# A change to a kernel

A Trainium2 kernel in raw Bass. Each change is traced through the code before it is run; then its result is given, and at the end why.

## The inputs

The reference program's inputs, by name, type and shape:

~~~text
x: float32 [16, 56, 512]
ctx_4096: float32 [16, 1500, 512]
L0_attn_norm_w: float32 [512]
L0_attn_in_proj_w: float32 [18560, 512]
L0_attn_conv_w: float32 [10240, 4]
L0_attn_conv_b: float32 [10240]
L0_attn_dt_bias: float32 [128]
L0_attn_A_log: float32 [128]
L0_attn_Dp: float32 [128]
L0_attn_gnorm_w: float32 [8192]
L0_attn_out_proj_w: float32 [512, 8192]
L0_ffn_W_base: float32 [512, 512]
L0_ffn_b_base: float32 [512]
L0_ffn_W_router: float32 [8, 512]
L0_ffn_lora_A: float32 [8, 16, 512]
L0_ffn_lora_B: float32 [8, 512, 16]
~~~

## The kernel

This version passes the check below. Parts that the changes do not touch are left out, as marked.

~~~python
import concourse.bass as bass
from concourse import mybir
from contextlib import ExitStack
f32 = mybir.dt.float32
f32r = mybir.dt.float32r
ALU = mybir.AluOpType
ACT = mybir.ActivationFunctionType
AX = mybir.AxisListType
P = 128
SEQS, LEN, DM = 16, 56, 512
TOK = SEQS * LEN
PAD = 64
PAIRS = SEQS // 2
HALF = TOK // 2
KT = DM // P
TT = TOK // P
# ... lines 17 to 38 left out
def layer_kernel(nc, A):
    ctx = ExitStack()
    with ctx:
        def sb(name, shape, dt=f32, stack=ctx):
            return stack.enter_context(nc.sbuf_tensor(name, shape, dt))
        def pb(name, shape):
            return ctx.enter_context(nc.psum_tensor(name, shape, f32))
        def sem(name):
            return ctx.enter_context(nc.semaphore(name))
        acc = sb("acc", [P, TT, DM])
        ident = sb("ident", [P, P])
# ... lines 50 to 83 left out
        causal_hi = sb("causal_hi", [P, LEN], f32, mix)
        wo_hi = sb("wo_hi", [P, 4, DM], f32r, mix)
        wo_lo = sb("wo_lo", [P, 4, DM], f32r, mix)
        y_hi = sb("y_hi", [P, 4, TOK], f32r, mix)
        y_lo = sb("y_lo", [P, 4, TOK], f32r, mix)
        part = sb("part", [P, TT, DM], f32, mix)
        gnorm = sb("gnorm", [P, GROUPS * CT], f32, mix)
        norm_w = sb("norm_w", [P, KT], f32, mix)
# ... lines 92 to 103 left out
        ssq = sb("ssq", [P, TT], f32, mix)
        spare = part[:].rearrange("p t d -> p (t d)")
        cs_all, dt_all = spare[:, 0:SEQS * PAD], spare[:, SEQS * PAD:2 * SEQS * PAD]
        mix.close()
# ... lines 108 to 125 stand in the diff
            nmax=1, esum=1, rsum=1, mv2=2, var2=1, rstd2=1, mv3=2, var3=1, rstd3=1,
            lg=8, nlm=1, le=8, lsum=1, lr=1, pr=8, v1=1, k1=8, km1=1, oh1=8, p2=8, v2=1, k2=8, km2=1,
            sel=8, top=8, tsum=1, tr=1, wgt=8, st2=6, st3=6)
        smalls = sb("smalls", [P, sum(widths.values())], f32, att)
        S, at = {}, 0
        for n, k in widths.items():
            S[n], at = smalls[:, at:at + k], at + k
        att.close()
        bank = pb("bank", [P, 8, 512])
# ... lines 135 to 138 left out
        turn = bank[:, 4, :]
        pv = bank[:, 5, :]
        ffn = bank[:, 6, :]
        misc = bank[:, 7, :]
        cs_dram = nc.dram_tensor("cs_scratch", (2, HEADS, PAIRS, LEN), f32).ap()
        names = """params_loaded dtw_loaded consts_set pool_step sqs_done ms0_set r0_set h_scaled
            hT_done h_evac_hi h_evac_lo dtw_hi dtw_lo dt_proj dt_act dt_dve cs_stored cst_done cst_evac
# ... lines 146 to 152 stand in the diff
            hw_done hw_tr hw_evac ffn_done ffn_read var3_done rstd3_done out_ready dstep""".split()
        s = {n: sem(n) for n in names}
        w_loaded = [sem(f"w_loaded{i}") for i in range(3)]
        wo_loaded = [sem(f"wo_loaded{i}") for i in range(2)]
# ... lines 157 to 163 stand in the diff
                if per * g + k > 0:
                    eng.wait_ge(semaphore, per * g + k)
            else:
                eng.wait_ge(semaphore, g * per + k)
# ... lines 168 to 175 left out
        def bank_seqs(t):
            return t.rearrange("p h (b i) -> p (h b) i", i=PAD)[:, :, 0:LEN]
        def every_other(ap, b):
            return ap.rearrange("p (q b) i -> p b q i", b=2)[:, b]
        def real(ap):
            return ap.rearrange("p (b i) -> p b i", b=SEQS)[:, :, 0:LEN]
# ... lines 182 to 186 left out
        LAST = GROUPS - 1
        last_bank = (0, 1, 2, 3, 6, 7, 5)
        def wait_unit(eng, unit):
            eng.wait_ge(unit_loaded[slot_of(unit)], 32 * (unit // RING + 1) + 16 * (unit // KR == PAIRS - 1))
# ... lines 191 to 197 stand in the diff
        block = ctx.enter_context(nc.Block())
        def over_groups(eng, body):
            for g in range(GROUPS):
                body(g)
        @block.sync
        def _(sp):
            x = A["x"].rearrange("(t p) d -> p t d", p=P)
            for i, (lo, hi) in enumerate(((0, 2), (2, 4), (4, TT))):
                sp.dma_start(part[:, lo:hi, :], x[:, lo:hi, :]).then_inc(x_loaded[i], 16)
            sp.dma_start(wo_raw[:, 0, :], A["w_dt"]).then_inc(s["dtw_loaded"], 16)
            for dst, src in ((norm_w[:], A["norm_w"]), (dt_bias[:], A["dt_bias"]), (a_log[:], A["a_log"]),
                             (conv_w[:], A["conv_w"].rearrange("p (t k) -> p t k", k=TAPS)),
                             (conv_b[:], A["conv_b"]), (gnorm[:], A["gnorm"]),
                             (skip[0:HD, :], A["skip"][0:1, :].broadcast_to([HD, GROUPS * CT])),
                             (skip[HD:P, :], A["skip"][1:2, :].broadcast_to([HD, GROUPS * CT]))):
                sp.dma_start(dst, src).then_inc(s["params_loaded"], 16)
            def load_w(g, idx):
                if not w_exists(g, idx):
                    return
                wait(sp, s["w_low"], WT, g, idx - 2)
                sp.dma_start(w_raw[:, idx % 3, :], A["w_in"][g * WT + idx, :, :]
                             ).then_inc(w_loaded[idx % 3], 16)
            def load_wo(g, c):
                if not within(g, c):
                    return
                wait(sp, s["wo_low"], CT, g, c - 1)
                if isinstance(g, int) and g == 0 and c == 0:
                    sp.wait_ge(s["dtw_lo"], 1)
                sp.dma_start(wo_raw[:, c % 2, :], A["w_out"][g * CT + c, :, :]).then_inc(wo_loaded[c % 2], 16)
            def load_cs(g, c):
                if not within(g, c):
                    return
                wait(sp, s["m_done"], CT, g, c - 3)
                for half in range(2):
                    src = cs_dram[half, bass.ds(g * 16 + 2 * c, 2), :, :].rearrange("h p i -> (h p i)")
                    sp.dma_start(decay[PAD * half:PAD * half + LEN, c % 4, :],
                                 src.unsqueeze(0).broadcast_to([LEN, TOK])).then_inc(cs_loaded[c % 4], 16)
            for idx in range(2):
                load_w(0, idx)
            sp.dma_start(acc[:], x).then_inc(s["residual_loaded"], 16)
            for idx in range(2, 8):
                load_w(0, idx)
            sp.wait_ge(s["cs_all_set"], 1)
# ... lines 241 to 244 left out
            sp.wait_ge(s["cs_stored"], 32)
            sp.wait_ge(s["zeroed"], 1)
            for c in range(3):
                load_cs(0, c)
            def group(g):
                for st in range(CT):
# ... lines 251 to 257 left out
                    if g == LAST and st == CT - 1:
                        sp.wait_ge(s["cb_done"], GROUPS)
                        sp.wait_ge(s["d_done"], GROUPS * CT)
                        sp.wait_ge(s["m_done"], GROUPS * CT - 2)
                        load_unit(0)
                    load_wo(g, st)
            rows = A["context"].rearrange("s p n -> (s p) n")
            def load_unit(unit):
                r, slot = unit % KR, slot_of(unit)
                for q in range(2):
                    first = (2 * (unit // KR) + q) * KP
                    spans = ((0, P),) if first + P <= SEQS * KP else ((0, 112), (112, KP))
                    for lo, hi in spans:
                        sp.dma_start(piece(unit)[lo:hi, q, :],
                                     rows[first + lo:first + hi, r * UNIT:(r + 1) * UNIT]
                                     ).then_inc(unit_loaded[slot], 16)
            over_groups(sp, group)
            sp.wait_ge(s["silu_done"], GROUPS * 10)
            sp.wait_ge(s["m_done"], GROUPS * CT)
            load_unit(1)
            sp.wait_ge(s["yres_done"], GROUPS * CT)
            load_unit(2)
            sp.wait_ge(s["outb_done"], GROUPS * TT)
            for unit in range(KR, RING):
# ... lines 282 to 288 stand in the diff
                sp.dma_start(dst, src).then_inc(s["ffn_loaded"], 16)
            for u in range(PAIRS):
                if 1 <= u < PAIRS - 1:
                    for r in range(KR):
# ... lines 293 to 299 stand in the diff
            g_ = nc.gpsimd
            g_.memset(ones[:], 1.0)
            g_.memset(epsc[:], -0.5)
            g_.memset(ident[:], 0.0).then_inc(s["pool_step"], 1)
            g_.memset(causal[:], 1.0)
            g_.memset(causal_hi[:], 1.0).then_inc(s["pool_step"], 1)
            pool.wait_ge(s["pool_step"], 2)
            g_.affine_select(out=ident[:], in_=ident[:], compare_op=ALU.not_equal, fill=1.0, base=0,
                             pattern=[[-1, P]], channel_multiplier=1)
            for mask, base in ((causal, 0), (causal_hi, PAD)):
                last = g_.affine_select(out=mask[:], in_=mask[:], compare_op=ALU.is_ge, fill=0.0, base=base,
                                        pattern=[[1, LEN]], channel_multiplier=-1)
            last.then_inc(s["consts_set"], 1)
            g_.memset(spread[:], 0.0).then_inc(s["pool_step"], 1)
            pool.wait_ge(s["consts_set"], 1)
            pool.wait_ge(s["pool_step"], 3)
            for q in range(2):
                last = g_.tensor_copy(spread[:, PAD * q:PAD * q + LEN], ident[:, LEN * q:LEN * (q + 1)])
            last.then_inc(s["spread_set"], 1)
            g_.memset(decay[:].rearrange("p a n -> p (a n)"), 0.0)
            g_.memset(bmat[:], 0.0)
            for e in range(EXP):
                g_.memset(order[:, e:e + 1], float(EXP - e))
            g_.memset(cmat[:], 0.0).then_inc(s["zeroed"], 1)
            for i, (lo, hi) in enumerate(((0, 4), (4, TT))):
                pool.wait_ge(s["ms0_set"], i + 1)
                g_.tensor_tensor(r0[:, lo:hi], ms0[:, lo:hi], epsc[:, lo:hi], ALU.pow).then_inc(s["r0_set"], 1)
            def split_low(g, idx):
# ... lines 328 to 332 left out
                g_.tensor_tensor(w_lo[:, slot, :], w_raw[:, slot, :], w_hi[:, slot, :].bitcast(f32),
                                 ALU.subtract).then_inc(s["w_low"], 1)
            pool.wait_ge(s["h_scaled"], TT)
            pool.wait_ge(s["dtw_hi"], 1)
            g_.tensor_tensor(wo_lo[:, 0, :], wo_raw[:, 0, :], wo_hi[:, 0, :].bitcast(f32),
                             ALU.subtract).then_inc(s["dtw_lo"], 1)
# ... lines 339 to 341 left out
            g_.tensor_tensor(acc[:], acc[:], acc[:], ALU.add).then_inc(s["residual_set"], 1)
            def y_low(g, c):
# ... lines 344 to 346 left out
                g_.tensor_tensor(y_lo[:, c % 4, :], yg[:, c % 2, :], y_hi[:, c % 4, :].bitcast(f32),
                                 ALU.subtract).then_inc(s["y_low"], 1)
            def add_squares(g, c):
# ... lines 350 to 352 left out
                g_.tensor_tensor(out=sqsum[:], in0=sq[:], in1=sqsum[:], op=ALU.add).then_inc(s["sqsum_done"], 1)
            def group_rms(g):
                wait(pool, s["ms_done"], 1, g, 0)
                g_.tensor_tensor(rg[:], ms[:], epsc[:], ALU.pow).then_inc(s["rg_done"], 1)
# ... lines 357 to 371 left out
            def ln1_scale(t):
                pool.wait_ge(s["ln1_var"], 2 * t + 2)
                g_.tensor_tensor(rstd1[:, t:t + 1], var1[:, t:t + 1], epsc[:, 0:1], ALU.pow).then_inc(s["ln1_pool"], 1)
                pool.wait_ge(s["ln1_pool"], t + 1)
                g_.tensor_tensor(shift1[:, t:t + 1], nmean1[:, t:t + 1], rstd1[:, t:t + 1],
                                 ALU.mult).then_inc(s["ln1_rstd"], 1)
            ln1_scale(0)
            pool.wait_ge(s["p_done"], GROUPS * CT)
            pool.wait_ge(s["m_done"], GROUPS * CT)
# ... lines 381 to 388 stand in the diff
                    at, end = lo + LEN * q, lo + LEN * (q + 1)
# ... lines 390 to 403 stand in the diff
            load_x1(1)
            def rstd2(u):
                pool.wait_ge(s["var2_done"], u + 1)
                g_.tensor_tensor(S["rstd2"], S["var2"], epsc[:, 0:1], ALU.pow).then_inc(s["rstd2_done"], 1)
            def rstd3(u):
# ... lines 409 to 431 stand in the diff
            pool.wait_ge(s["last_stored"], 32)
        @block.scalar
        def _(act):
            a = nc.scalar.activation
            for t in range(TT):
# ... lines 437 to 439 left out
                a(sq[:, 0:DM], part[:, t, :], ACT.Square, accum_out=ssq0[:, t:t + 1]).then_inc(s["sqs_done"], 1)
            act.wait_ge(s["params_loaded"], 16 * 8)
            act.wait_ge(s["dtw_loaded"], 16)
            a(wo_hi[:, 0, :], wo_raw[:, 0, :], ACT.Copy).then_inc(s["dtw_hi"], 1)
            def split_high(g, idx):
# ... lines 445 to 448 left out
                a(w_hi[:, idx % 3, :], w_raw[:, idx % 3, :], ACT.Copy).then_inc(s["w_high"], 1)
            split_high(0, 0)
            split_high(0, 1)
            for r, n in ((0, 4), (1, 3)):
                for k in range(KT):
                    i = 2 * k + r
                    act.wait_ge(s["hT_done"], KT * r + k + 1)
                    a(h_hi[:, k, r * 512:r * 512 + n * P], [proj[0], proj[1], yt, ob][i // 2][:, i % 2, 0:n * P],
                      ACT.Copy, scale=norm_w[:, k:k + 1]).then_inc(s["h_evac_hi"], 1)
            act.wait_ge(s["dt_proj"], 1)
            a(seqs(yg[:, 0, :]), bank_seqs(proj[1]), ACT.Identity,
              bias=dt_bias[:, 0:1]).then_inc(s["dt_act"], 1)
# ... lines 461 to 466 left out
            a(yg[:, 1, :], yg[:, 1, :], ACT.Ln, bias=1.0).then_inc(s["dt_act"], 1)
            def dt_token_major(i):
                act.wait_ge(s["cst_done"], i + 1)
                dst = (cs_j if i < 2 else dt_j)[:, 4 * (i % 2):4 * (i % 2) + 4, :]
                a(dst, bank[:, (4, 5, 7, 6)[i], :].rearrange("p (q h) -> p q h", q=4),
                  ACT.Copy).then_inc(s["cst_evac"], 1)
# ... lines 473 to 477 left out
            def silu(g, m, dst):
# ... lines 479 to 481 left out
                a(real(dst), seqs(conv[:, m % 2, :]), ACT.Silu).then_inc(s["silu_done"], 1)
# ... lines 483 to 491 left out
            def y_high(g, c):
# ... lines 493 to 496 left out
                a(y_hi[:, c % 4, :], yg[:, c % 2, :], ACT.Copy).then_inc(s["y_high"], 1)
# ... lines 498 to 506 left out
            def wo_high(g, c):
# ... lines 508 to 511 left out
                a(wo_hi[:, c % 4, :], wo_raw[:, c % 2, :], ACT.Copy,
                  scale=gnorm[:, bass.ds(g * CT + c, 1)]).then_inc(s["wo_high"], 1)
# ... lines 514 to 522 left out
            def group(g, steps=CT):
                live = has_group(g)
                first = isinstance(g, int) and g == 0
                for st in range(steps):
# ... lines 527 to 539 left out
                    if live:
# ... lines 541 to 555 left out
                        if first and st == 0:
                            act.wait_ge(s["dt_dve"], 5)
                            a(real(cs_all), seqs(sq[:]), ACT.Copy).then_inc(s["cs_all_set"], 1)
# ... lines 559 to 578 left out
                        if st == 5:
                            if first:
                                act.wait_ge(s["cs_stored"], 32)
                            for t in range(TT):
                                wait(act, s["outa_done"], TT, g, t + 1)
                                wait(act, s["sum_done"], TT, g, 0)
                                a(part[:, t, :], ob[:, t % 2, :], ACT.Copy).then_inc(s["outa_evac"], 1)
# ... lines 586 to 596 left out
            def queries(u):
                act.wait_ge(s["q_tr"], u + 1)
                act.wait_ge(s["s_mm"], 2 * u)
                src = turn.rearrange("p (k t) -> p k t", k=KT)
                for c in range(4):
                    for row in range(4):
                        last = a(qT[SQ * row:SQ * (row + 1), :, c, :], src[SQ * c:SQ * (c + 1)], ACT.Copy)
                last.then_inc(s["q_set"], 1)
            def first_queries():
                act.wait_ge(s["q_tr"], 1)
# ... lines 607 to 609 left out
                src = turn.rearrange("p (k t) -> p k t", k=KT)
                for half in range(2):
                    ks = slice(2 * half, 2 * half + 2)
                    for c in range(4):
                        for row in range(4):
                            last = a(qT[SQ * row:SQ * (row + 1), ks, c, :], src[SQ * c:SQ * (c + 1), ks], ACT.Copy)
                        if half == 0 or c < 3:
                            last.then_inc(s["q0_part"], 1)
                last.then_inc(s["q_set"], 1)
            def router_exp(u):
                act.wait_ge(s["lg_done"], u + 1)
# ... lines 621 to 627 stand in the diff
                at_least(act, s["z2_done"], u)
                a(probs[:].rearrange("p j (a i) -> p a j i", i=SQ), scores.rearrange("p a (j i) -> p a j i", i=SQ),
                  ACT.Exp, bias=S["nmax"], accum_out=S["esum"]).then_inc(s["exps_done"], 1)
            def probs_evac(u, r):
                act.wait_ge(s["pT_tr"], KR * u + r + 1)
                at_least(act, s["v_mm"], KR * (u - 1) + r + 1)
                a(probsT[:, KB * r:KB * (r + 1), :], bank[:, r, :].rearrange("p (j t) -> p j t", j=KB),
                  ACT.Copy).then_inc(s["pT_evac12"], 1)
# ... lines 636 to 638 left out
            for u in range(PAIRS):
                if u >= 1:
                    x2_evac(u - 1)
                probs_exp(u)
                if u >= 1:
                    router_exp(u - 1)
                probs_evac(u, 1)
                probs_evac(u, 2)
                if u + 1 < PAIRS:
# ... lines 648 to 657 stand in the diff
            v = nc.vector
            v.memset(hid[:].rearrange("p a n -> p (a n)"), 0.0)
            keep = sqsum[:]
            v.memset(keep, 1.0).then_inc(s["dt_dve"], 1)
            dve.wait_ge(s["dt_dve"], 1)
            v.memset(keep.rearrange("p (b i) -> p b i", i=LEN)[:, :, 0:1], 0.0)
            dve.wait_ge(s["zeroed"], 1)
            v.tensor_reduce(own[:], ident[:].rearrange("p (i a) -> p a i", a=SUB), AX.X, ALU.add)
            v.tensor_copy(causal[PAD:P, :], causal_hi[PAD:P, :]).then_inc(s["dstep"], 1)
            dve.wait_ge(s["dstep"], 1)
            for i, (lo, hi) in enumerate(((0, 4), (4, TT))):
                dve.wait_ge(s["sqs_done"], hi)
                v.tensor_scalar(ms0[:, lo:hi], ssq0[:, lo:hi], 1.0 / DM, RMS_EPS, ALU.mult,
                                ALU.add).then_inc(s["ms0_set"], 1)
# ... lines 672 to 675 left out
            for r, n in ((0, 4), (1, 3)):
                for k in range(KT):
                    i = 2 * k + r
                    dve.wait_ge(s["h_evac_hi"], KT * r + k + 1)
                    v.scalar_tensor_tensor(out=h_lo[:, k, r * 512:r * 512 + n * P],
# ... lines 681 to 683 left out
                                           op0=ALU.mult, op1=ALU.subtract).then_inc(s["h_evac_lo"], 1)
            dve.wait_ge(s["hT_done"], 8)
            v.memset(spare[:, 0:2 * SEQS * PAD], 0.0).then_inc(s["dt_dve"], 1)
            dve.wait_ge(s["dt_act"], 5)
            dve.wait_ge(s["dt_dve"], 2)
            v.scalar_tensor_tensor(out=real(dt_all), in0=seqs(yg[:, 0, :]), scalar=0.0,
                                   in1=seqs(yg[:, 1, :]), op0=ALU.max, op1=ALU.add).then_inc(s["dt_dve"], 1)
# ... lines 691 to 693 left out
            def running_sum():
                dve.wait_ge(s["dt_dve"], 4)
                v.tensor_tensor_scan(sq[:], keep, yg[:, 0, :], 0.0, ALU.mult, ALU.add).then_inc(s["dt_dve"], 1)
            def taps(g, idx, col, m):
                dst, src = seqs(conv[:, m % 2, :]), bank_seqs(proj[idx % 2])
                for sh in range(1, TAPS):
# ... lines 700 to 703 left out
                    v.scalar_tensor_tensor(out=dst[:, :, sh:LEN], in0=src[:, :, 0:LEN - sh],
                                           scalar=conv_w[:, bass.ds(col, 1), TAPS - 1 - sh],
                                           in1=dst[:, :, sh:LEN], op0=ALU.mult,
                                           op1=ALU.add).then_inc(s["conv_tap"], 1)
# ... lines 708 to 727 left out
            def wo_low(g, c):
                if not within(g, c):
                    return
                wait(dve, s["wo_high"], CT, g, c + 1)
                v.scalar_tensor_tensor(out=wo_lo[:, c % 4, :], in0=wo_raw[:, c % 2, :],
                                       scalar=gnorm[:, bass.ds(g * CT + c, 1)],
                                       in1=wo_hi[:, c % 4, :].bitcast(f32), op0=ALU.mult,
                                       op1=ALU.subtract).then_inc(s["wo_low"], 1)
# ... lines 736 to 747 left out
            def differences(g, c):
# ... lines 749 to 752 left out
                v.tensor_tensor(t, t, bc(cs_j[:, :, bass.ds(g * 16 + 2 * c, 2)].rearrange("p q h -> p h q"), 3, LEN),
                                ALU.subtract).then_inc(s["d_done"], 1)
# ... lines 755 to 768 left out
            def group_squares(g):
# ... lines 770 to 774 left out
                v.tensor_reduce(ssq[:], picked[:], AX.X, ALU.add).then_inc(s["ss_summed"], 1)
                wait(dve, s["ss_summed"], 1, g, 0)
                v.tensor_scalar(ms[:], ssq[:], 1.0 / (CT * P), RMS_EPS, ALU.mult, ALU.add).then_inc(s["ms_done"], 1)
            def add_output(g, t):
# ... lines 779 to 784 left out
                v.tensor_tensor(part[:, t, :], ob[:, (t + 1) % 2, :], part[:, t, :],
                                ALU.add).then_inc(s["psum_added"], 1)
                wait(dve, s["psum_added"], TT, g, t - TT + 1)
                v.scalar_tensor_tensor(out=acc[:, t, :], in0=part[:, t, :], scalar=rg[:, t:t + 1],
                                       in1=acc[:, t, :], op0=ALU.mult, op1=ALU.add).then_inc(s["sum_done"], 1)
            def last_halves(t):
# ... lines 791 to 793 left out
                v.tensor_tensor(part[:, t, :], bank[:, last_bank[t], :], part[:, t, :],
                                ALU.add).then_inc(s["psum_added"], 1)
            def last_sum(t):
                dve.wait_ge(s["psum_added"], LAST * TT + t + 1)
                dve.wait_ge(s["rg_done"], GROUPS)
                v.scalar_tensor_tensor(out=acc[:, t, :], in0=part[:, t, :], scalar=rg[:, t:t + 1],
                                       in1=acc[:, t, :], op0=ALU.mult, op1=ALU.add).then_inc(s["sum_done"], 1)
# ... lines 801 to 811 left out
            def norm1_stats(t):
                dve.wait_ge(s["sum_done"], (GROUPS - 1) * TT + t + 1)
                v.bn_stats(stats[:], acc[:, t, :]).then_inc(s["ln1_step"], 1)
# ... lines 815 to 817 left out
                v.tensor_scalar(var1[:, t:t + 1], mv1[:, t, 1:2], LN_EPS, None, ALU.add).then_inc(s["ln1_var"], 1)
# ... lines 819 to 865 left out
            v.tensor_tensor(y_lo[:, 3, :], yg[:, 1, :], y_hi[:, 3, :].bitcast(f32),
                            ALU.subtract).then_inc(s["y_low_last"], 1)
# ... lines 868 to 887 left out
            def link(ins):
                ins.then_inc(s["dstep"], 1)
                steps[0] += 1
                dve.wait_ge(s["dstep"], steps[0])
            def score_max(u):
                dve.wait_ge(s["s_mm"], 2 * (u + 1))
                at_least(dve, s["exps_done"], u)
                v.tensor_reduce(S["nmax"], scores, AX.XY, ALU.max, negate=True).then_inc(s["nmax_done"], 1)
            def probs_evac(u):
                dve.wait_ge(s["pT_tr"], KR * u + 1)
                at_least(dve, s["v_mm"], KR * (u - 1) + 1)
                v.tensor_copy(probsT[:, 0:KB, :], bank[:, 0, :].rearrange("p (j t) -> p j t", j=KB)
                              ).then_inc(s["pT_evac0"], 1)
            def norm2_sum(u):
# ... lines 902 to 909 stand in the diff
                link(v.bn_stats(S["st2"], x2[:, u % 2, :]))
                link(v.bn_aggr(S["mv2"], S["st2"]))
                v.tensor_scalar(S["var2"], S["mv2"][:, 1:2], LN_EPS, None, ALU.add).then_inc(s["var2_done"], 1)
            def norm2_apply(u):
# ... lines 914 to 919 stand in the diff
                v.tensor_reduce(S["nlm"], S["lg"], AX.X, ALU.max, negate=True).then_inc(s["lg_done"], 1)
            def route(u):
                dve.wait_ge(s["le_done"], u + 1)
                link(v.reciprocal(S["lr"], S["lsum"]))
                link(v.tensor_scalar(S["pr"], S["le"], S["lr"], None, ALU.mult))
                link(v.tensor_reduce(S["v1"], S["pr"], AX.X, ALU.max))
                link(v.scalar_tensor_tensor(out=S["k1"], in0=S["pr"], scalar=S["v1"], in1=order[:],
                                            op0=ALU.is_equal, op1=ALU.mult))
                link(v.tensor_reduce(S["km1"], S["k1"], AX.X, ALU.max))
                link(v.tensor_scalar(S["oh1"], order[:], S["km1"], None, ALU.is_equal))
                link(v.scalar_tensor_tensor(out=S["p2"], in0=S["oh1"], scalar=-4.0, in1=S["pr"], op0=ALU.mult,
                                            op1=ALU.add))
                link(v.tensor_reduce(S["v2"], S["p2"], AX.X, ALU.max))
                link(v.scalar_tensor_tensor(out=S["k2"], in0=S["p2"], scalar=S["v2"], in1=order[:],
                                            op0=ALU.is_equal, op1=ALU.mult))
                link(v.tensor_reduce(S["km2"], S["k2"], AX.X, ALU.max))
                link(v.scalar_tensor_tensor(out=S["sel"], in0=order[:], scalar=S["km2"], in1=S["oh1"],
                                            op0=ALU.is_equal, op1=ALU.add))
                link(v.tensor_tensor(S["top"], S["sel"], S["pr"], ALU.mult))
                link(v.tensor_reduce(S["tsum"], S["top"], AX.X, ALU.add))
                link(v.reciprocal(S["tr"], S["tsum"]))
                link(v.tensor_scalar(S["wgt"], S["top"], S["tr"], LORA_SCALE, ALU.mult, ALU.mult))
                v.tensor_tensor(hw.rearrange("p (e r) -> p e r", r=RANK),
                                misc[:, 0:P].rearrange("p (e r) -> p e r", r=RANK), bc(S["wgt"], 2, RANK),
                                ALU.mult).then_inc(s["hw_done"], 1)
            def hw_evac(u):
                dve.wait_ge(s["hw_tr"], u + 1)
                v.tensor_copy(hwT, misc[:, 0:P]).then_inc(s["hw_evac"], 1)
# ... lines 948 to 962 stand in the diff
                if u >= 1:
                    norm2_stats(u - 1)
                if 2 <= u < PAIRS:
                    norm3_sum(u - 2)
# ... lines 967 to 969 left out
                    norm3_sum(u - 2)
                if u >= 2:
                    norm3_stats(u - 2)
                    norm3_apply(u - 2)
# ... lines 974 to 979 stand in the diff
                    route_logits(u - 1)
                if following:
                    keys_part(u + 1, 2 if u >= 1 else 0, 0)
                if u < PAIRS:
# ... lines 984 to 1008 left out
        def _(pe):
            mm, tr = nc.tensor.matmul, nc.tensor.transpose
# ... lines 1011 to 1020 left out
            def product(out, hi, lo, as_scaled=False):
                for k in range(KT):
                    if as_scaled:
                        pe.wait_ge(s["h_evac_lo"], max(KT + k + 1, KT + 2))
# ... lines 1025 to 1033 left out
            def dt_token_major(i):
                pe.wait_ge(s["cs_all_set"], 1)
# ... lines 1036 to 1075 left out
            def out_product(t, b, g, done):
                for c in range(4):
                    if t == 0 and c in (0, 3):
                        wait(pe, s["y_low"], CT, g, done - (c == 0))
                        wait(pe, s["wo_low"], CT, g, done - (c == 0))
# ... lines 1081 to 1093 left out
            def sum_last_squares():
                pe.wait_ge(s["yres_done"], GROUPS * CT)
                pe.wait_ge(s["sqsum_done"], 7 * LAST + CT - 3)
                for n, squares in enumerate((sqsum, sq, sq_last)):
                    if n:
                        pe.wait_ge(s["sq_done"], LAST * CT + CT - 2 + n)
                    for i in range(P // SUB):
                        last = mm(bank[SUB * i:SUB * (i + 1), 4, 0:TT * SUB].rearrange("p (t a) -> p t a", a=SUB),
# ... lines 1102 to 1104 left out
            def last_part(t, c):
                tok = slice(t * P, (t + 1) * P)
                for i, (y, w) in enumerate(((y_hi, wo_hi), (y_hi, wo_lo), (y_lo, wo_hi))):
                    last = mm(bank[:, last_bank[t], :], y[:, c % 4, tok], w[:, c % 4, :], start=(c == 4 and i == 0),
                              stop=(c == 7 and i == 2))
                return last
            def last_ready(c):
                wait(pe, s["wo_low"], CT, LAST, c + 1)
                if c == CT - 1:
                    pe.wait_ge(s["y_low_last"], 1)
# ... lines 1115 to 1124 stand in the diff
                pe.wait_ge(s["ss_picked"], GROUPS)
                pe.wait_ge(s["spread_set"], 1)
                for k in range(KT):
                    last = mm(turn[:, k * P:(k + 1) * P], acc[:, 0, k * P:(k + 1) * P], spread[:],
                              start=True, stop=True)
                last.then_inc(s["q_tr"], 1)
# ... lines 1131 to 1221 left out
            def score_first():
# ... lines 1223 to 1225 left out
                for c in range(4):
                    pe.wait_ge(s["q0_part"], c + 1)
# ... lines 1228 to 1231 left out
                for c in range(4):
                    if c < 3:
                        pe.wait_ge(s["q0_part"], 5 + c)
# ... lines 1235 to 1239 left out
            def turn_x2(u):
                pe.wait_ge(s["x2_done"], u + 1)
                if u == 0:
                    pe.wait_ge(s["psum_added"], GROUPS * TT)
                at_least(pe, s["hw_evac"], u)
                for k in range(KT):
                    last = tr(misc[:, k * P:(k + 1) * P], x2[:, u % 2, k * P:(k + 1) * P], ident[:])
                last.then_inc(s["x2_tr"], 1)
# ... lines 1248 to 1258 left out
                        turn_x2(u - 1)
                    last = score_block(b)
                    if b % 8 == 7:
                        last.then_inc(s["s_mm"], 1)
# ... lines 1263 to 1275 stand in the diff
            def lora(u):
                pe.wait_ge(s["hw_evac"], u + 1)
                mm(ffn, hwT, wlb[:], start=False, stop=True).then_inc(s["ffn_done"], 1)
            def turn_probs(u, r):
                if r == 0:
                    pe.wait_ge(s["exps_done"], u + 1)
                for j in range(KB):
                    last = tr(bank[:, r, j * P:(j + 1) * P], probs[:, KB * r + j, :], ident[:])
                last.then_inc(s["pT_tr"], 1)
            def values(u, r):
                wait_unit(pe, KR * u + r)
                if r == 0:
                    at_least(pe, s["z2_done"], u)
# ... lines 1289 to 1293 left out
                for j in range(KB):
                    for q in range(2):
                        last = mm(pv[PAD * q:PAD * (q + 1), :], probsT[0:KP, KB * r + j, PAD * q:PAD * (q + 1)],
                                  piece(KR * u + r)[0:KP, q, j * DM:(j + 1) * DM],
# ... lines 1298 to 1321 left out
def layouts(inputs):
# ... lines 1323 to 1337 left out
    w_base = flat("L0_ffn_W_base").reshape(DM, KT, P).transpose(2, 1, 0).reshape(P, KT * DM)
# ... lines 1339 to 1373 left out
~~~

## The check

Each version is built for the chip and then run in the instruction-level simulator with its race detector on. The run must end, and the outputs must be finite and agree with the reference within bounds. A version can fail by a data race, a semaphore race, a deadlock, NaN or inf, wrong values, a read of memory that it has not written, or a refusal by the build. The simulator fills memory that was never written with NaN and refuses most reads of bytes that still belong to an earlier tile.

## Change 1, to the kernel above

~~~diff
--- before.py
+++ after.py
@@ -108,18 +108,23 @@
         att = ExitStack()
         keysT = sb("keysT", [P, 2, NB, KJ, SQ], f32, att)
         ring_a = sb("ring_a", [P, KR, 2, UNIT], f32, att)
-        x1p = sb("x1p", [P, 3, DM], f32, att)
+        x1p = sb("x1p", [P, 2, DM], f32, att)
         qT = sb("qT", [P, KT, 4, P], f32, att)
         ring_b = sb("ring_b", [P, RING - KR, 2, UNIT], f32, att)
         probs = sb("probs", [P, KJ, P], f32, att)
         probsT = probs
         x2 = sb("x2", [P, 2, DM], f32, att)
         x2T = sb("x2T", [P, KT, P], f32, att)
-        wbT = sb("wbT", [P, KT, DM], f32, att)
+        x2hi = sb("x2hi", [P, KT - 1, P], f32r, att)
+        x2lo = sb("x2lo", [P, KT - 1, P], f32r, att)
+        wb_hi = sb("wb_hi", [P, KT - 1, DM], f32r, att)
+        with ExitStack() as raw:
+            wb_raw = sb("wb_raw", [P, KT - 1, DM], f32, raw)
+        wb_lo = sb("wb_lo", [P, KT - 1, DM], f32r, att)
+        wb_end = sb("wb_end", [P, DM], f32, att)
         waT = sb("waT", [P, KT, P + EXP], f32, att)
         wlb = sb("wlb", [P, DM], f32, att)
         bias = sb("bias", [P, DM], f32, att)
-        z3 = sb("z3", [P, 2, DM], f32, att)
         hw = sb("hw", [P, P], f32, att)[:]
         hwT = sb("hwT", [P, P], f32, att)[:]
         widths = dict(
@@ -146,7 +151,7 @@
             w_high w_low w_used tap0_done conv_tap silu_done gate_done t_done hd_done y_done yres_done
             p_done y_high y_low sq_done sqsum_done d_done abs_done exp_done m_done cb_done cbm_done
             ss_done ss_picked ss_summed ms_done rg_done outa_done outa_evac outb_done psum_added sum_done
-            wo_high wo_low zeroed z3_set last_stored cs_all_set y_low_last q0_part spread_set
+            wo_high wo_low zeroed z3_set last_stored wb_high wb_low x2hi_set x2lo_set cs_all_set y_low_last q0_part spread_set
             residual_loaded residual_set ln1_step ln1_pool ln1_var ln1_rstd x1_set ffn_loaded x1p_zero
             q_tr q_set lowest_set kT_set s_mm v_mm nmax_done exps_done pT_tr pT_evac0 pT_evac12
             z2_done var2_done rstd2_done x2_done x2_tr x2_evac route_done lg_done le_done
@@ -157,7 +162,7 @@
         cs_loaded = [sem(f"cs_loaded{i}") for i in range(4)]
         unit_loaded = [sem(f"unit_loaded{i}") for i in range(RING)]
         x_loaded = [sem(f"x_loaded{i}") for i in range(3)]
-        x1_loaded = [sem(f"x1_loaded{i}") for i in range(3)]
+        x1_loaded = [sem(f"x1_loaded{i}") for i in range(2)]
         stored = [sem(f"stored{i}") for i in range(2)]
         def wait(eng, semaphore, per, g, k):
             if isinstance(g, int):
@@ -191,7 +196,7 @@
         def x1_pieces(u):
             return sum(1 + ((2 * u + q) * LEN // P != ((2 * u + q + 1) * LEN - 1) // P) for q in range(2))
         def x1_landed(u):
-            return 16 * sum(x1_pieces(k) for k in range(u % 3, u + 1, 3))
+            return 16 * sum(x1_pieces(k) for k in range(u % 2, u + 1, 2))
         def at_least(eng, semaphore, value):
             if value > 0:
                 eng.wait_ge(semaphore, value)
@@ -282,7 +287,8 @@
                 load_unit(unit)
             sp.wait_ge(s["sum_done"], GROUPS * TT)
             sp.wait_ge(s["q_tr"], 1)
-            for dst, src in ((wbT[:], A["w_base"].rearrange("p (k n) -> p k n", k=KT)),
+            for dst, src in ((wb_raw[:], A["w_base"].rearrange("p (k n) -> p k n", k=KT)[:, 0:KT - 1]),
+                             (wb_end[:], A["w_base"].rearrange("p (k n) -> p k n", k=KT)[:, KT - 1]),
                              (waT[:], A["w_a"].rearrange("p (k n) -> p k n", k=KT)),
                              (wlb[:], A["w_b"]),
                              (bias[:], A["b_base"].broadcast_to([P, DM]))):
@@ -293,7 +299,7 @@
                         sp.wait_ge(s["v_mm"], KR * (u - 1) + r + 1)
                         load_unit(KR * (u + 1) + r)
             sp.wait_ge(s["out_ready"], PAIRS)
-            sp.dma_start(A["out"][(2 * PAIRS - 2) * LEN:(2 * PAIRS - 1) * LEN, :], z3[0:LEN, (PAIRS - 1) % 2, :]
+            sp.dma_start(A["out"][(2 * PAIRS - 2) * LEN:(2 * PAIRS - 1) * LEN, :], x2[0:LEN, (PAIRS - 1) % 2, :]
                          ).then_inc(s["last_stored"], 16)
         @block.gpsimd
         def _(pool):
@@ -381,8 +387,8 @@
             pool.wait_ge(s["hd_done"], 2 * GROUPS * CT)
             g_.memset(x1p[:].rearrange("p a d -> p (a d)"), 0.0).then_inc(s["x1p_zero"], 1)
             def load_x1(u):
-                at_least(pool, s["z2_done"], u - 2)
-                at_least(pool, s["q_tr"], u - 2)
+                at_least(pool, s["z2_done"], u - 1)
+                at_least(pool, s["q_tr"], u - 1)
                 lo, hi = 2 * LEN * u, 2 * LEN * (u + 1)
                 pool.wait_ge(s["x1_set"], (hi - 1) // P + 1)
                 for q in range(2):
@@ -390,14 +396,14 @@
                     row = PAD * q
                     while at < end:
                         n = min(end, (at // P + 1) * P) - at
-                        g_.dma_start(x1p[row:row + n, u % 3, :], acc[at % P:at % P + n, at // P, :]
-                                     ).then_inc(x1_loaded[u % 3], 16)
+                        g_.dma_start(x1p[row:row + n, u % 2, :], acc[at % P:at % P + n, at // P, :]
+                                     ).then_inc(x1_loaded[u % 2], 16)
                         at, row = at + n, row + n
             def store(u):
                 pool.wait_ge(s["out_ready"], u + 1)
                 for q in range(2):
                     g_.dma_start(A["out"][(2 * u + q) * LEN:(2 * u + q + 1) * LEN, :],
-                                 z3[PAD * q:PAD * q + LEN, u % 2, :]).then_inc(stored[u % 2], 16)
+                                 x2[PAD * q:PAD * q + LEN, u % 2, :]).then_inc(stored[u % 2], 16)
             pool.wait_ge(s["x1p_zero"], 1)
             load_x1(0)
             ln1_scale(1)
@@ -409,23 +415,28 @@
                 pool.wait_ge(s["var3_done"], u + 1)
                 g_.tensor_tensor(S["rstd3"], S["var3"], epsc[:, 0:1], ALU.pow).then_inc(s["rstd3_done"], 1)
             def add_bias(u):
-                pool.wait_ge(s["x2_done"], u + 1)
-                at_least(pool, stored[u % 2], 32 * (u // 2))
+                pool.wait_ge(s["x2_tr"], u + 1)
                 if u == 0:
-                    pool.wait_ge(s["ffn_loaded"], 64)
-                g_.tensor_tensor(z3[:, u % 2, :], x2[:, u % 2, :], bias[:], ALU.add).then_inc(s["z3_set"], 1)
+                    pool.wait_ge(s["ffn_loaded"], 80)
+                g_.tensor_tensor(x2[:, u % 2, :], x2[:, u % 2, :], bias[:], ALU.add).then_inc(s["z3_set"], 1)
+            def base_low():
+                pool.wait_ge(s["wb_high"], 1)
+                g_.tensor_tensor(wb_lo[:], wb_raw[:], wb_hi[:].bitcast(f32),
+                                 ALU.subtract).then_inc(s["wb_low"], 1)
             for u in range(PAIRS + 1):
                 if u >= 1:
                     rstd2(u - 1)
+                if 1 <= u < PAIRS - 1:
+                    load_x1(u + 1)
                 if u >= 2:
                     rstd3(u - 2)
                     store(u - 2)
+                if u == 1:
+                    base_low()
                 if u >= 1:
                     add_bias(u - 1)
                 if u + 2 < TT:
                     ln1_scale(u + 2)
-                if u < PAIRS - 2:
-                    load_x1(u + 2)
             rstd3(PAIRS - 1)
             for i in range(2):
                 pool.wait_ge(stored[i], 32 * (PAIRS // 2 - i))
@@ -621,7 +632,10 @@
                 a(S["le"], S["lg"], ACT.Exp, bias=S["nlm"], accum_out=S["lsum"]).then_inc(s["le_done"], 1)
             def x2_evac(u):
                 act.wait_ge(s["x2_tr"], u + 1)
-                a(x2T[:], misc.rearrange("p (k t) -> p k t", k=KT), ACT.Copy).then_inc(s["x2_evac"], 1)
+                at_least(act, s["ffn_done"], u)
+                src = misc.rearrange("p (k t) -> p k t", k=KT)
+                a(x2T[:], src, ACT.Copy).then_inc(s["x2_evac"], 1)
+                a(x2hi[:], src[:, 0:KT - 1], ACT.Copy).then_inc(s["x2hi_set"], 1)
             def probs_exp(u):
                 act.wait_ge(s["nmax_done"], u + 1)
                 at_least(act, s["pT_tr"], KR * u)
@@ -648,10 +662,13 @@
                     queries(u + 1)
                 if u + 2 < TT:
                     first_norm(u + 2)
+                if u == 0:
+                    act.wait_ge(s["ffn_loaded"], 80)
+                    a(wb_hi[:], wb_raw[:], ACT.Copy).then_inc(s["wb_high"], 1)
             x2_evac(PAIRS - 1)
             router_exp(PAIRS - 1)
             act.wait_ge(s["out_ready"], PAIRS)
-            act.dma_start(A["out"][(2 * PAIRS - 1) * LEN:2 * PAIRS * LEN, :], z3[PAD:PAD + LEN, (PAIRS - 1) % 2, :]
+            act.dma_start(A["out"][(2 * PAIRS - 1) * LEN:2 * PAIRS * LEN, :], x2[PAD:PAD + LEN, (PAIRS - 1) % 2, :]
                           ).then_inc(s["last_stored"], 16)
         @block.vector
         def _(dve):
@@ -902,8 +919,9 @@
                 dve.wait_ge(s["exps_done"], u + 1)
                 link(v.reciprocal(S["rsum"], S["esum"]))
                 dve.wait_ge(s["v_mm"], KR * (u + 1))
-                dve.wait_ge(x1_loaded[u % 3], x1_landed(u))
-                v.scalar_tensor_tensor(out=x2[:, u % 2, :], in0=pv, scalar=S["rsum"], in1=x1p[:, u % 3, :],
+                at_least(dve, stored[u % 2], 32 * (u // 2))
+                dve.wait_ge(x1_loaded[u % 2], x1_landed(u))
+                v.scalar_tensor_tensor(out=x2[:, u % 2, :], in0=pv, scalar=S["rsum"], in1=x1p[:, u % 2, :],
                                        op0=ALU.mult, op1=ALU.add).then_inc(s["z2_done"], 1)
             def norm2_stats(u):
                 dve.wait_ge(s["z2_done"], u + 1)
@@ -914,6 +932,12 @@
                 dve.wait_ge(s["rstd2_done"], u + 1)
                 v.tensor_scalar(x2[:, u % 2, :], x2[:, u % 2, :], S["mv2"][:, 0:1], S["rstd2"], ALU.subtract,
                                 ALU.mult).then_inc(s["x2_done"], 1)
+            def x2_low(u):
+                dve.wait_ge(s["x2_evac"], u + 1)
+                dve.wait_ge(s["x2hi_set"], u + 1)
+                at_least(dve, s["ffn_done"], u)
+                v.tensor_tensor(x2lo[:], x2T[:, 0:KT - 1, :], x2hi[:].bitcast(f32),
+                                ALU.subtract).then_inc(s["x2lo_set"], 1)
             def route_logits(u):
                 dve.wait_ge(s["route_done"], u + 1)
                 link(v.tensor_copy(S["lg"], misc[:, P:P + EXP]))
@@ -948,15 +972,15 @@
             def norm3_sum(u):
                 dve.wait_ge(s["ffn_done"], u + 1)
                 dve.wait_ge(s["z3_set"], u + 1)
-                v.tensor_tensor(z3[:, u % 2, :], ffn, z3[:, u % 2, :], ALU.add).then_inc(s["ffn_read"], 1)
+                v.tensor_tensor(x2[:, u % 2, :], ffn, x2[:, u % 2, :], ALU.add).then_inc(s["ffn_read"], 1)
             def norm3_stats(u):
                 dve.wait_ge(s["ffn_read"], u + 1)
-                link(v.bn_stats(S["st3"], z3[:, u % 2, :]))
+                link(v.bn_stats(S["st3"], x2[:, u % 2, :]))
                 link(v.bn_aggr(S["mv3"], S["st3"]))
                 v.tensor_scalar(S["var3"], S["mv3"][:, 1:2], LN_EPS, None, ALU.add).then_inc(s["var3_done"], 1)
             def norm3_apply(u):
                 dve.wait_ge(s["rstd3_done"], u + 1)
-                v.tensor_scalar(z3[:, u % 2, :], z3[:, u % 2, :], S["mv3"][:, 0:1], S["rstd3"], ALU.subtract,
+                v.tensor_scalar(x2[:, u % 2, :], x2[:, u % 2, :], S["mv3"][:, 0:1], S["rstd3"], ALU.subtract,
                                 ALU.mult).then_inc(s["out_ready"], 1)
             for u in range(PAIRS + 1):
                 following = 1 <= u + 1 < PAIRS
@@ -974,6 +998,8 @@
                 if following and u >= 1:
                     keys_part(u + 1, 0, 0)
                     keys_part(u + 1, 1, 0)
+                if u >= 1:
+                    x2_low(u - 1)
                 if u < PAIRS:
                     score_max(u)
                 if u >= 1:
@@ -1115,10 +1141,10 @@
                 else:
                     wait(pe, s["y_low"], CT, LAST, c + 1)
             def turn_queries(u):
-                pe.wait_ge(x1_loaded[u % 3], x1_landed(u))
+                pe.wait_ge(x1_loaded[u % 2], x1_landed(u))
                 pe.wait_ge(s["q_set"], u)
                 for k in range(KT):
-                    last = tr(turn[:, k * P:(k + 1) * P], x1p[:, u % 3, k * P:(k + 1) * P], ident[:])
+                    last = tr(turn[:, k * P:(k + 1) * P], x1p[:, u % 2, k * P:(k + 1) * P], ident[:])
                 last.then_inc(s["q_tr"], 1)
             def turn_first_queries():
                 pe.wait_ge(s["x1_set"], 1)
@@ -1263,13 +1289,22 @@
             def feed_forward(u):
                 pe.wait_ge(s["x2_evac"], u + 1)
                 if u == 0:
-                    pe.wait_ge(s["ffn_loaded"], 64)
+                    pe.wait_ge(s["ffn_loaded"], 80)
                 for k in range(KT):
                     last = mm(misc[:, 0:P + EXP], x2T[:, k, :], waT[:, k, :], start=(k == 0), stop=(k == KT - 1))
                 last.then_inc(s["route_done"], 1)
                 at_least(pe, s["ffn_read"], u)
-                for k in range(KT):
-                    mm(ffn, x2T[:, k, :], wbT[:, k, :], start=(k == 0), stop=False)
+                mm(ffn, x2T[:, KT - 1, :], wb_end[:], start=True, stop=False)
+                pe.wait_ge(s["x2hi_set"], u + 1)
+                for k in range(KT - 1):
+                    mm(ffn, x2hi[:, k, :], wb_hi[:, k, :], start=False, stop=False)
+                if u == 0:
+                    pe.wait_ge(s["wb_low"], 1)
+                for k in range(KT - 1):
+                    mm(ffn, x2hi[:, k, :], wb_lo[:, k, :], start=False, stop=False)
+                pe.wait_ge(s["x2lo_set"], u + 1)
+                for k in range(KT - 1):
+                    mm(ffn, x2lo[:, k, :], wb_hi[:, k, :], start=False, stop=False)
             def turn_hw(u):
                 pe.wait_ge(s["hw_done"], u + 1)
                 tr(misc[:, 0:P], hw, ident[:]).then_inc(s["hw_tr"], 1)
~~~

### Trace

1. The diff, hunk by hunk.
 - Allocation: x1p drops from 3 slots to 2. wbT and z3 go. x2hi, x2lo, wb_hi, wb_raw with wb_lo at the same place, and wb_end are new.
 - Names: wb_high, wb_low, x2hi_set and x2lo_set are added. x1_loaded shrinks to 2, and x1_landed strides by 2.
 - SP: five ffn loads instead of four. The last store reads x2.
 - Pool: load_x1 waits for u - 1 and runs one pair ahead. store reads x2, add_bias works in x2, and base_low is new.
 - ACT: x2_evac gains a ffn_done wait and a second activation from misc. wb_hi is made at the end of trip 0.
 - DVE: norm2_sum waits on stored, x2_low is new, and norm3 works in x2.
 - PE: turn_queries uses u % 2. feed_forward becomes one f32 product plus nine f32r products.

2. Does wb_lo over wb_raw lose data? `with ExitStack() as raw:` frees wb_raw just before wb_lo is allocated, and both are 3*512*4 = 6144 bytes. ACT reads wb_raw after `act.wait_ge(s["ffn_loaded"], 80)` and increments wb_high. Pool then waits wb_high and computes wb_lo from wb_raw element for element at the same addresses. PE reads wb_lo after wb_low. This closes at `pool.wait_ge(s["wb_high"], 1)`.

3. ffn_loaded counts. The tuple has wb_raw, wb_end, waT, wlb and bias, so 5*16 = 80. All three waits ask for 80, the full total.

4. x1p with two slots. load_x1(0) and load_x1(1) come before the loop, and trips u = 1..6 load pairs 2..7. For pair 2 the waits are z2_done >= 1 and q_tr >= 1, so pair 0 has been consumed. For pair 7 they are 6 and 6, so pair 5 has. x1_set for pair 2 needs (336-1)//128+1 = 3, which ln1_scale(2) in Pool's trip 0 allows. For pair 7 it needs 7. Each slot's semaphore gets new increments only after its readers have passed their waits. Can PE block itself in turn_queries(u + 1), which now depends on z2_done >= u? probs_exp(u) already needs that value through `at_least(act, s["z2_done"], u)`. The PE call's position is left out, so this stays unproven, with no sign of a cycle.

5. x2 in place. add_bias(u) writes after `pool.wait_ge(s["x2_tr"], u + 1)`, when the transposes have read x2. norm3_sum waits z3_set, and store waits out_ready. norm2_sum(u) rewrites the slot after stored >= 32*(u//2): for u = 2 that is 32, both DMAs of store(0), and for u = 7 it is 96, stores 1, 3 and 5. No other store on that semaphore can be in flight then. The final Pool waits, 128 and 96, match stores 0..6. The slot reuse is ordered.

6. x2_low(u) reads x2T and x2hi after x2_evac and x2hi_set, and overwrites x2lo after ffn_done >= u. The operands are SBUF f32 views with an f32r output, as for y_lo. Does placing it before score_max hang DVE? It needs turn_x2(u), and the printed PE fragment has turn_x2(u - 1) among the score blocks that feed s_mm, so score_max depended on that already. ACT's new ffn_done >= u concerns lora(u - 1), which must precede feed_forward(u) because that restarts the ffn bank. No cycle appears.

7. misc, PSUM bank 7. ACT now reads it twice:
 `a(x2T[:], src, ACT.Copy).then_inc(s["x2_evac"], 1)`
 `a(x2hi[:], src[:, 0:KT - 1], ACT.Copy).then_inc(s["x2hi_set"], 1)`
 The second read covers misc columns 0..383. The x2_evac increment sits on the first activation, so it fires while the second is still to run. PE in feed_forward has `pe.wait_ge(s["x2_evac"], u + 1)` and then
 `mm(misc[:, 0:P + EXP], x2T[:, k, :], waT[:, k, :], start=(k == 0), ...)`,
 which writes misc columns 0..135 (P + EXP = 136). `pe.wait_ge(s["x2hi_set"], u + 1)` stands only after these four matmuls and the wb_end product.

8. Could some other edge order the second read before the write? At u = 0 the extra wait is ffn_loaded, and ACT has already passed 80 before x2_evac(0), so it adds nothing. In middle trips a left-out PE wait on a later ACT increment, such as exps_done of the next pair, might lie ahead of feed_forward.
 The last pair settles it. After the loop ACT runs x2_evac(7), then router_exp(7), which needs lg_done and so route_done(7). After the x2hi copy, therefore, ACT can signal nothing but x2hi_set before feed_forward(7)'s route matmuls complete. x2hi_set reaches DVE's x2_low(7), whose x2lo_set PE awaits only later in feed_forward. DVE's next printed step, route_logits(7), waits route_done. Pool sees nothing from x2_low. So no path leads from the x2hi read to the first misc matmul of pair 7.

9. Consequence. ACT reads 384 columns of bank 7 on all 128 partitions while PE may write 136 of them. The Trainium skill's page on PSUM says two engines on one bank and quadrant at once is a collision error and asks for semaphores guarding by bank. Here it is also a plain overlap of bytes: x2hi could take router logits in place of x2. The old code had a single read of misc under x2_evac, so it lacked this hole.

10. The remaining places. The new matmul operands are f32r on both sides of each product, and wb_end pairs f32 with f32. The ffn group starts once with `start=True` and is closed by lora. Each wait for ffn_read precedes the start. SBUF growth is 5376 - 4608 words, 3072 bytes per partition. The total cannot be formed from the printed lines.

11. Weighing. The slot, count and in-place changes close. The unordered pair on misc, ACT's x2hi copy against PE's router matmuls, is certain for the last pair whatever the hidden PE order, and a race detector does not need the times to coincide. Space and hidden queue positions are only possible faults. The forecast is a data race on PSUM bank 7.

Verdict before the run: it fails with a data race (chance of passing: 4 in 100).

### Result

The version failed with a data race.

~~~text
PsumBankConflict: PSUM bank conflict (core 0): PE WRITE(bank) and the earlier Activation READ(bank) both use PSUM bank 7, partitions 0-31, and nothing orders them: the earlier instruction is Activation instruction #827 and engine PE is only synchronized with Activation instructions through #826.
Prior Instruction I-3764 : ACT Activation out=[dt.float32r@x2hi_set:[[384, 128], [1, 384]]] in=[dt.float32@bank_set+3584:[[4096, 128], [1, 384]], 0, 1, 0] func=ActivationFunctionType.Copy  update:S[x2hi_set]++1
Current Instruction I-15678 :  PE Matmult wait:S[ffn_loaded]>=80 out=[dt.float32@bank_set+3584:[[4096, 128], [1, 136]]] in=[dt.float32@waT_set:[[544, 128], [1, 136]], dt.float32@x2T_set:[[512, 128], [1, 128]]] start_tensor_calc=True stop_tensor_calc=False tile_size=(128, 128) tile_position=(0, 0) 
~~~

## Trying a fix

Step 7 found this fault. Activation #827, the copy into x2hi, reads 384 columns of bank 7; the PE Matmult writing 136 is synchronized only through #826. Its ffn_loaded >= 80 wait marks pair 0. The x2hi_set wait must move ahead of the router matmuls.

~~~diff
--- before.py
+++ after.py
@@ -1289,4 +1289,5 @@
             def feed_forward(u):
                 pe.wait_ge(s["x2_evac"], u + 1)
+                pe.wait_ge(s["x2hi_set"], u + 1)
                 if u == 0:
                     pe.wait_ge(s["ffn_loaded"], 80)
@@ -1296,5 +1297,4 @@
                 at_least(pe, s["ffn_read"], u)
                 mm(ffn, x2T[:, KT - 1, :], wb_end[:], start=True, stop=False)
-                pe.wait_ge(s["x2hi_set"], u + 1)
                 for k in range(KT - 1):
                     mm(ffn, x2hi[:, k, :], wb_hi[:, k, :], start=False, stop=False)
~~~

With both counts awaited first, both Activation reads of misc finish before the first router matmul of every pair. The x2hi copy directly follows the x2T copy and needs nothing from that feed_forward, so the earlier wait adds no cycle. No count or space changes. The remaining risk is a fault hidden behind the first: shifted buffers over older ones, or in-place x2 in later pairs. The printed waits there close, so a pass is likely. Chance of passing: 83 in 100.

The patched version passed the check.

The run confirms the cause: with `x2hi_set` awaited ahead of the router matmuls the check passes, though the patched version was not run on a chip. The patch cures the fault and gives up only the overlap of the x2hi copy with the router matmuls and the `wb_end` product. Another place is `x2_evac`: issue the x2hi copy first, so that the increment follows both reads, as `last.then_inc(...)` does in `queries`.

## Why change 1 failed

The deciding rule comes from the message and from the Trainium skill's PSUM page: accesses by two engines to one bank and quadrant need a semaphore between them. Before the change, the increment that freed `misc` sat on its only read in `x2_evac(u)`, so one wait covered it. On a chip the overlap could raise the collision error and give the read wrong data, or let x2hi take output of the route matmuls (only columns 128..135 of it are router logits); not run.

The trace in hindsight. The forecast before the first run was right. Steps 7 and 8 decided it. Step 8 proved the gap at the last pair and left middle trips open; the message shows it already at the first, u = 0.

Steps 4 and 6 rested partly on left-out PE lines. The patched version, which differs from the failing one only in where PE awaits `x2hi_set`, settles their doubts about a cycle, and step 10's about space, for the build and the simulator only.

To carry over. When a second read of a PSUM bank is added after the instruction that signals the bank free, check that the next access by another engine to that bank in the same quadrants, read or write, is ordered after the second read too, directly or through other waits, or that the read takes its data from elsewhere.
